# A change to a kernel

A Trainium2 kernel in raw Bass. Each change is traced through the code before it is run; then its result is given, and at the end why.

## The inputs

From the reference program:

~~~python
kernel_name = 'mk_gnn_ffn_d1_gnn_r8_42f988'
_drawn_inputs = setup_inputs
def setup_inputs(seed: int=0):
    np.random.seed(seed)
    _w = jnp.asarray
    def _rec_inputs():
        import jax
        import jax.numpy as jnp
        _gk = jax.random.key(seed)
        x = -0.0006008 + 1.001 * jax.random.normal(jax.random.fold_in(_gk, 1), (6250, 256), jnp.float32)
        src = jax.random.randint(jax.random.fold_in(_gk, 2), (100000,), 0, 6250, jnp.int32)
        dst = jax.random.randint(jax.random.fold_in(_gk, 3), (100000,), 0, 6250, jnp.int32)
        _o = jnp.argsort(dst, stable=True)
        src = src[_o]
        dst = dst[_o]
        return (x, src, dst)
    x, src, dst = _rec_inputs()
    def _L0_gnn_setup():
        import jax, jax.numpy as jnp
        import numpy as np
        N_NODES = 1250
        key = jax.random.key(seed)
        k1, k2, k3, k4 = jax.random.split(key, 4)
        h = jax.random.normal(k1, (N_NODES, 256), dtype=jnp.float32)
        edge_index = jax.random.randint(k2, (2, 40000), 0, N_NODES, dtype=jnp.int64)
        W = jax.random.normal(k3, (256, 512), dtype=jnp.float32) * (1.0 / np.sqrt(512.0))
        b = jax.random.normal(k4, (256,), dtype=jnp.float32) * 0.01
        return {'h': h, 'edge_index': edge_index, 'W': W, 'b': b}
    _L0_gnn_all = _L0_gnn_setup()
    _L0_gnn_in = {k: v for k, v in _L0_gnn_all.items() if k in ('W', 'b')}
    del _L0_gnn_all
    def _L0_ffn_setup():
        import jax, jax.numpy as jnp
        import numpy as np
        E = 8
        K = 2
        D = 256
        H = 512
        DOUT = 256
        EPS = 1e-05
        key = jax.random.key(seed)
        ks = jax.random.split(key, 9)
        s = 0.02
        return {'x': jax.random.normal(ks[0], (4, 1024, D), jnp.float32), 'gamma': 1.0 + 0.05 * jax.random.normal(ks[1], (D,), jnp.float32), 'beta': 0.05 * jax.random.normal(ks[2], (D,), jnp.float32), 'Wr': 0.01 * jax.random.normal(ks[3], (D, E), jnp.float32), 'br': jnp.zeros((E,), jnp.float32), 'W1': s * jax.random.normal(ks[4], (E, D, H), jnp.float32), 'b1': s * jax.random.normal(ks[5], (E, H), jnp.float32), 'W2': s * jax.random.normal(ks[6], (E, H, DOUT), jnp.float32), 'b2': s * jax.random.normal(ks[7], (E, DOUT), jnp.float32)}
    _L0_ffn_all = _L0_ffn_setup()
    _L0_ffn_in = {k: v for k, v in _L0_ffn_all.items() if k in ('gamma', 'beta', 'Wr', 'br', 'W1', 'b1', 'W2', 'b2')}
    del _L0_ffn_all
    return {'x': x, 'src': src, 'dst': dst, 'L0_gnn_W': _L0_gnn_in['W'], 'L0_gnn_b': _L0_gnn_in['b'], 'L0_ffn_gamma': _L0_ffn_in['gamma'], 'L0_ffn_beta': _L0_ffn_in['beta'], 'L0_ffn_Wr': _L0_ffn_in['Wr'], 'L0_ffn_br': _L0_ffn_in['br'], 'L0_ffn_W1': _L0_ffn_in['W1'], 'L0_ffn_b1': _L0_ffn_in['b1'], 'L0_ffn_W2': _L0_ffn_in['W2'], 'L0_ffn_b2': _L0_ffn_in['b2']}
def setup_inputs(seed=0):
    import zlib
    import numpy as np
    out = dict(_drawn_inputs(seed))
    spreads = {'L0_ffn_br': (0.0, 0.1)}
    factors = {'L0_gnn_b': 7.441,
     'L0_ffn_gamma': 7.443,
     'L0_ffn_beta': 6.444,
     'L0_ffn_b1': 8.0,
     'L0_ffn_b2': 5.237}
    for name, (base, spread) in spreads.items():
        noise = np.random.default_rng([zlib.crc32(name.encode()), seed]).standard_normal(out[name].shape)
        drawn = base * np.exp(spread * noise) if base else spread * noise
        out[name] = jnp.asarray(drawn.astype(out[name].dtype))
    for name, factor in factors.items():
        out[name] = (out[name] * factor).astype(out[name].dtype)
    return out
~~~

## The kernel

This version passes the check below. Parts that the changes do not touch are left out, as marked.

~~~python
import concourse.bass as bass
from concourse import mybir
F32 = mybir.dt.float32
BF16 = mybir.dt.bfloat16
I32 = mybir.dt.int32
U32 = mybir.dt.uint32
ALU = mybir.AluOpType
ACT = mybir.ActivationFunctionType
AX_X = mybir.AxisListType.X
ds = bass.ds
P = 128
EPS = 1e-5
class Signal:
    def __init__(self, nc, name):
        self.sem = nc.alloc_semaphore(name)
    def up(self, instruction):
        instruction.then_inc(self.sem, 1)
    def wait(self, engine, item=0):
        if item >= 0:
            engine.wait_ge(self.sem, item + 1)
class Own:
    def __init__(self, nc, name, engine):
        self.sem, self.engine, self.count = nc.alloc_semaphore(name), engine, 0
    def up(self, instruction):
        instruction.then_inc(self.sem, 1)
        self.count += 1
    def settle(self):
        self.engine.wait_ge(self.sem, self.count)
    def then(self, instruction):
        self.up(instruction)
        self.settle()
def build(nc, x, src, dst, gnn_w, gnn_b, gamma, beta, wr, br, w1, b1, w2, b2, out):
    pe, dve, act, pool, sp = nc.tensor, nc.vector, nc.scalar, nc.gpsimd, nc.sync
    N, D = x.shape
    (E,) = src.shape
    X, _, H = w1.shape
    DO = w2.shape[2]
    DC, HC = D // P, H // P
    NT = -(-N // P)
    ET = -(-E // P)
    TAIL = N - (NT - 1) * P
    LB = 7
    NLB = NT // LB
    assert NT == LB * NLB and D == 256 and DO == D and H == 512 and X == 8
    SPR = 17
    STEPS = ET + NT - 1
# ... lines 47 to 52 stand in the diff
    EXTRA = 15
    CLEARED = 21
    BOTH = 2 * SHARED
    TCELLS = CELLS + SHARED
    GB = 8
    GS = -(-TCELLS // GB)
    LAST = GB - 1
    assert BOTH <= GS <= P and LAST * GS <= CELLS
# ... lines 61 to 63 left out
    FULL_FS = FIRSTS - (FG - 1) * FS
    assert FS <= P and 0 < FULL_FS <= FS and NT + 1 <= P
    TABLE = ET + 1
    FULL_ROWS, REST = E // P, E % P
    assert FULL_ROWS == ET - 1 and REST
    NOWHERE = 2 * NT * P
# ... lines 70 to 98 stand in the diff
        return nc.alloc_semaphore(name)
    h_rows = nc.dram_tensor("h_rows", (NT * P, D), F32).ap()
# ... lines 101 to 106 stand in the diff
            n *= s
        v = base[:, offset:offset + n]
        if len(shape) == 2:
            v = v.rearrange("p (a b) -> p a b", a=shape[0])
        if len(shape) == 3:
            v = v.rearrange("p (a b c) -> p a b c", a=shape[0], b=shape[1])
        return v, offset + n
    singles = sb("singles", [65, NT, LINE], I32)
# ... lines 115 to 118 left out
    acc = sb("acc", [P, NT, GW])
    work = sb("work", [P, RING * GW + SPR * P])
    expert_buf = sb("expert_buf", [P, 2 * (ROW + D + H) + DC * H + YB * DO])
    pay = sb("pay", [P, 2, BM, ROW])
    rel = sb("rel", [P, GB * GS], BF16)
    srcs = sb("srcs", [P, GB * GS], I32)
    at_row = sb("at_row", [1, -(-BOTH // SPR), LINE], I32)
# ... lines 126 to 130 left out
    xn_t = sb("xn_t", [P, D])
    ident, ones, iota = sb("ident", [P, P]), sb("ones", [P, P]), sb("iota", [P, P])
    tri_b, ones_b = sb("tri_b", [P, P], BF16), sb("ones_b", [P, P], BF16)
    pcol = sb("pcol", [P, 1])
    base_row = slot_row[:, :, SPR]
    tok, valid = sb("tok", [P, NT]), sb("valid", [P, NT])
    trash = sb("trash", [P, 2, NT])
# ... lines 138 to 143 left out
    carry, qbase = sb("carry", [P, X]), sb("qbase", [P, X])
    served = sb("served", [P, X + 1])
    small = sb("small", [P, 6, BM])
    u1, sd2, rr, nm, dif, half = (small[:, n, :] for n in range(6))
    lg, top = sb("lg", [P, BM, X]), sb("top", [P, BM, X])
    topi = sb("topi", [P, BM, X], U32)
    e12 = sb("e12", [P, BM, 2])
# ... lines 151 to 167 stand in the diff
    pcol_i, step_i, qbase_i, e_idx = sb("pcol_i", [P, 1], I32), sb("step_i", [P, GB], I32), sb("qbase_i", [P, X], I32), sb("e_idx", [P, GB], I32)
    bound = sb("bound", [P, 2])
    xall, o = at(region, 0, NT, D)
    early, o = at(region, 0, SHARED + EXTRA, GW)
    assert o <= X * DC * H + X * HC * DO and SHARED * GW <= NT * D
    w1_sb, o = at(region, 0, X, DC, H)
# ... lines 174 to 212 left out
    before, o = at(pflat, o, 2)
# ... lines 214 to 223 left out
    pad_d, pad_s = pad_d.bitcast(I32), pad_s.bitcast(I32)
    assert o <= 2 * BM * ROW
    grow, o = at(wflat, 0, RING, GW)
    hot, o = at(wflat, o, SPR, P)
    qrow, xt, gel, ysb = [None] * 2, [None] * 2, [None] * 2, [None] * YB
    o = 0
    for h in range(2):
        qrow[h], o = at(eflat, o, ROW)
# ... lines 232 to 234 left out
    for h in range(YB):
        ysb[h], o = at(eflat, o, DO)
    b1_sb = gel[0][0:X, :]
    beta_at = at(gel[1], 0, DC, X * X)[0]
    psum = [nc.alloc_psum_tensor(f"psum{n}", [P, 512], F32) for n in range(8)]
    STEP_BANKS, PAIR, ROUTE, TURN, HID, COUNT = psum[0:3], psum[3], psum[4], psum[5], psum[6], psum[7]
    s_fst, s_dst, s_src, s_pads, s_gw, s_small, s_tail = (sem(n) for n in ("s_fst", "s_dst", "s_src", "s_pads", "s_gw", "s_small", "s_tail"))
    s_x = [sem(f"s_x{b}") for b in range(NLB)]
    s_hst = sem("s_hst")
# ... lines 244 to 254 stand in the diff
    eidx_up, rows_up, wgt_up, step_cols = (Signal(nc, n) for n in ("eidx_up", "rows_up", "wgt_up", "step_cols"))
    ln_var, ln_sd, ln_up, h_up = (Signal(nc, n) for n in ("ln_var", "ln_sd", "ln_up", "h_up"))
    dst_f, src_f, dst_t, src_t, rel_up, srcs_up, ring_ones, acc_zero = (
        Signal(nc, n) for n in ("dst_f", "src_f", "dst_t", "src_t", "rel_up", "srcs_up", "ring_ones", "acc_zero"))
    summed, added, hot_up = Signal(nc, "summed"), Signal(nc, "added"), Signal(nc, "hot_up")
    deg_up, agg_up, pair_up, pair_cp, prod_up, x1_up = (Signal(nc, n) for n in ("deg_up", "agg_up", "pair_up", "pair_cp", "prod_up", "x1_up"))
    var_up, sd_up, rr_up, xn_up = (Signal(nc, n) for n in ("var_up", "sd_up", "rr_up", "xn_up"))
    lt_up, lt_cp, lg_up, dif_up, ex_up, both_up, rank_up, rank_cp, place_up, total_up, list_up = (
# ... lines 263 to 270 stand in the diff
    def upto(n):
        return BOTH + n * (STEPS - BOTH) // NT
    def ends(t):
        return [r for r in range(NT) if upto(r + 1) - 1 == t]
    def behind(t, n, late):
        return [r for r in ends(t - n) if r < NT - 1] + [r for r in ends(t - late) if r == NT - 1]
    def gathered(t):
        return t - SHARED if t >= BOTH else t // 2 if t % 2 == 0 else None
    def place_of(g):
        return early[:, g, :] if g < SHARED + EXTRA else grow[:, (g - SHARED - EXTRA) % RING, :]
    def slot_batch(r):
        return next(b for b in range(NB) if r < BATCHES[b][1])
    GROUPS = [g for b, (lo, hi) in enumerate(BATCHES) for g in ((b, lo, hi - 1), (b, hi - 1, hi)) if g[1] < g[2]]
    def closes(t, n, late):
        return [g for g, (_, _, hi) in enumerate(GROUPS) if upto(hi) - 1 == t - (n if hi < NT else late)]
    def logits_at(t):
        return [r for _, lo, hi in GROUPS for r in range(lo, hi) if upto(hi) - 1 + (13 + 2 * (r - lo) if hi < NT else 5) == t]
    def size(b):
        return BATCHES[b][1] - BATCHES[b][0]
    def after(b, n):
        return upto(BATCHES[b][1]) - 1 + n
    CHOICE = [after(b, 15) for b in range(NB - 1)] + [after(NB - 1, 6)]
    RANKS = [t + 2 for t in CHOICE]
    PLACES = [t + 3 for t in CHOICE[:-1]] + [CHOICE[-1] + 2]
    LISTS = [t + 1 for t in PLACES]
    SCATTER = [t + AHEAD + 2 for t in PLACES]
    SCATTER = [t if t < STEPS else max(p + 1, STEPS) for t, p in zip(SCATTER, PLACES)]
    begin_at = []
    for b in range(NB):
        t = SCATTER[b] + 2 * size(b) + 7 if SCATTER[b] < STEPS else max(PLACES[b] + 8, STEPS + 5)
        for j in range(UPTO[b], UPTO[b + 1]):
            if begin_at:
                t = max(t, begin_at[-1] + (PACE if begin_at[-1] + PACE < STEPS else 3))
            begin_at.append(STEPS if STEPS - CLEAR <= t < STEPS else t)
# ... lines 305 to 323 stand in the diff
        return next(b for b in range(NB) if j < UPTO[b + 1])
    def cell(j):
        return LISTED[batch_of(j)] + j - UPTO[batch_of(j)]
    def experts(engine, name, b):
        n = UPTO[b + 1] - UPTO[b]
        regs = [engine.alloc_register(f"{name}{b}_{i}") for i in range(n)]
        engine.load(regs, ew_i[0:1, LISTED[b]:LISTED[b] + n])
        return [engine.snap(g, donate=True, min_val=0, max_val=X - 1) for g in regs]
    def in_tail(j):
        return begin_at[j] >= STEPS
# ... lines 334 to 347 left out
    def sync_head():
# ... lines 349 to 358 left out
        sp.dma_start(xall[0:TAIL, NT - 1, :], x[(NT - 1) * P:N, :]).then_inc(s_tail, 16)
# ... lines 360 to 365 left out
        sp.dma_start(gb_row, gnn_b.unsqueeze(0)).then_inc(s_small, 16)
# ... lines 367 to 369 left out
        sp.dma_start(br_row, br.unsqueeze(0)).then_inc(s_small, 16)
    COPIED = [[0], [1, 2], [3], [], [], [], [4, 5, 6]]
    def copy_x(b):
        rows = slice(b * LB * P, min((b + 1) * LB * P, N))
        sp.dma_start(x_rows[rows, :], x[rows, :]).then_inc(s_xrows, 16)
    def sync_stream():
        rows_up.wait(sp)
# ... lines 377 to 388 stand in the diff
                    summed.wait(sp, BOTH - 1)
                    sp.dma_start(w1_sb[:, e, :, :], w1[e].rearrange("(c p) h -> p c h", p=P)).then_inc(s_w1, 16)
                if t == BOTH + 46 + 5 * e:
                    summed.wait(sp, BOTH + EXTRA - 1)
                    sp.dma_start(w2_sb[:, e, :, :], w2[e].rearrange("(k p) o -> p k o", p=P)).then_inc(s_w2, 16)
            if t == 30:
                sp.dma_start(b2_bc[:, :, :], b2.unsqueeze(0).broadcast_to([P, X, DO])).then_inc(s_w2, 16)
            for r in [0] if t == -1 else [q + 1 for q in ends(t - 9) if q + 1 < NT]:
                x1_up.wait(sp, r - 1)
# ... lines 398 to 433 stand in the diff
        pads_up.wait(act, 1)
        act.dma_start(fst_i[0:FULL_FS, FG - 1:FG], firsts[(FG - 1) * FS:FIRSTS].unsqueeze(1), allow_slow_non_contiguous=True).then_inc(s_fst, 16)
        full = FULL_ROWS * P
        act.dma_start(comb[0:FULL_ROWS, 0:P], dst[0:full].rearrange("(a b) -> a b", b=P)).then_inc(s_dst, 16)
        act.dma_start(comb[0:FULL_ROWS, P:2 * P], src[0:full].rearrange("(a b) -> a b", b=P)).then_inc(s_src, 16)
        act.dma_start(comb[FULL_ROWS:ET, 0:REST], dst[full:E].unsqueeze(0)).then_inc(s_pads, 16)
        act.dma_start(comb[FULL_ROWS:ET, P:P + REST], src[full:E].unsqueeze(0)).then_inc(s_pads, 16)
        for b in range(NLB):
# ... lines 442 to 444 left out
            for t in range(b * LB, (b + 1) * LB):
                i = act.activation(xall[:, t, :], xall[:, t, :], ACT.Identity, bias=nmr[:, t:t + 1], scale=rstd[:, t:t + 1])
            h_up.up(i)
        consts_up.wait(act)
        acc_zero.up(act.copy(acc[:, CLEARED:NT, :], zcol[:, 0:1].unsqueeze(1).broadcast_to([P, NT - CLEARED, GW])))
    def scalar_stream():
        expert = {}
        for t in range(END):
            for r in behind(t, 1, 1):
# ... lines 454 to 462 left out
            if 169 <= t < 169 + 3 * X and t % 3 == 169 % 3:
                for c in range(DC):
                    i = act.activation(w1_sb[:, (t - 169) // 3, c, :], w1_sb[:, (t - 169) // 3, c, :], ACT.Identity, scale=gam[:, c:c + 1])
                w1_up.up(i)
            for g in closes(t, 10, 2):
                b, lo, hi = GROUPS[g]
                cols = slice(lo - BATCHES[b][0], hi - BATCHES[b][0])
                var_up.wait(act, g)
                sd_up.up(act.activation(sd2[:, cols], u1[:, cols], ACT.Sqrt))
            for g in closes(t, 12, 2):
                b, lo, hi = GROUPS[g]
                rr_up.wait(act, g)
                if b >= 2:
                    act.wait_ge(s_sent[b - 2], 16 * 2 * size(b - 2))
                for r in range(lo, hi):
                    n = r - BATCHES[b][0]
                    xn_up.up(act.activation(pay[:, b % 2, n, 0:D], acc[:, r, 0:D], ACT.Identity, bias=nm[:, n:n + 1], scale=rr[:, n:n + 1]))
            for r in logits_at(t):
# ... lines 481 to 487 stand in the diff
                    continue
                dif_up.wait(act, b)
                n = BATCHES[b][1] - BATCHES[b][0]
                ex_up.up(act.activation(half[:, 0:n], dif[:, 0:n], ACT.Tanh, scale=0.5))
            for j in begins(t):
                if j == 0:
                    w1_up.wait(act, X - 1)
                if j in UPTO:
                    list_up.wait(act, batch_of(j))
                    expert[batch_of(j)] = experts(act, "a", batch_of(j))
                hid_up.wait(act, j - 1)
                e = expert[batch_of(j)][j - UPTO[batch_of(j)]]
                w1c_up.up(act.copy(w1_now, w1_sb[:, ds(e, 1), :, :].rearrange("p a c h -> p (a c) h")))
                qt_up.wait(act, j)
                xt_up.up(act.copy(xt[j % 2], turned(j)[:, 0:D]))
            for j in begins(t - 3):
                hid_up.wait(act, j)
                y_up.wait(act, j - 2)
                e = expert[batch_of(j)][j - UPTO[batch_of(j)]]
# ... lines 507 to 515 stand in the diff
        pool.iota(step_i[:, :], [[GS, GB]], channel_multiplier=1)
        iotas.up(pool.iota(qbase_i[:, :], [[QUEUE, X]], channel_multiplier=0))
        acc_clear.up(pool.memset(acc[:, 0:CLEARED, :], 0.0))
        eidx_up.wait(pool)
        pool.wait_ge(s_dst, 16)
        pool.wait_ge(s_src, 16)
        pool.wait_ge(s_pads, 16 * 6)
        for g in range(GB):
            pool.indirect_dma_start(tab_i[0:GS, g, :], None, comb, bass.IndirectOffsetOnAxis(e_idx[0:GS, g:g + 1], 0)).then_inc(s_tab, 16)
    def gpsimd_stream():
        pool.wait_ge(s_hst, 16 * NLB)
        srcs_up.wait(pool)
        for t in range(END):
            g = gathered(t) if t < STEPS else None
            if g is not None:
                if g >= RING:
                    pool.wait_ge(got[g % RING], 16 * (g // RING))
                if g >= SHARED + EXTRA + RING:
                    summed.wait(pool, t - RING)
                cell_of = CELLS + g if g < SHARED else t
                pool.indirect_dma_start(place_of(g)[:, 0:D], None, h_rows,
                                        bass.IndirectOffsetOnAxis(srcs[:, cell_of:cell_of + 1], 0)).then_inc(got[g % RING], 16)
            for b in range(NB):
                for n in range(2 * size(b)):
# ... lines 540 to 568 stand in the diff
        for side in range(2):
            for g in range(FG):
                i = pe.matmul(psum[0][0:NT, side:side + 1], under[0:FS, g, side:side + NT], ones[0:FS, 0:1], start=(g == 0), stop=(g == FG - 1))
        spread.up(i)
        new_up.wait(pe)
        pe.matmul(psum[7][0:NT, 0:1], tri_b[0:NT, 0:NT], new_b[0:NT, :], start=True, stop=True)
        before_up.up(pe.matmul(psum[7][0:NT, 1:2], ones_b[0:NT, 0:NT], new_b[0:NT, :], start=True, stop=True))
# ... lines 576 to 580 left out
        for g in range(GB):
            cells, part = slice(2 * g, 2 * g + 2), ind[0:NT, g * GS:(g + 1) * GS]
            i = pe.matmul(psum[6][0:GS, cells], part, coef[0:NT, :], start=True, stop=(0 < g < LAST))
            if g == 0:
                pe.matmul(psum[6][0:GS, cells], ind_open[0:NT, :], coef_open[0:NT, :], start=False, stop=False)
                i = pe.matmul(psum[6][0:GS, cells], ind_close[0:NT, :], coef_close[0:NT, :], start=False, stop=True)
# ... lines 587 to 615 left out
    def tensor_stream():
# ... lines 617 to 620 left out
        for t in range(END):
            if t < STEPS:
                r, k = divmod(t, SPR)
                g = gathered(t)
                if g is not None:
                    pe.wait_ge(got[g % RING], 16 * (g // RING + 1))
                if t < BOTH:
# ... lines 628 to 632 left out
                    rows = early[:, ds(pe.snap(places[k], donate=True, min_val=0, max_val=SHARED - 1), 1), :].rearrange("p a c -> p (a c)")
                else:
                    rows = place_of(g)
# ... lines 636 to 639 left out
            for r in behind(t, 3, 1):
                agg_up.wait(pe, r)
                pe.wait_ge(s_own, 32 * (r + 1))
                x1_up.wait(pe, r - 1)
# ... lines 644 to 700 left out
            for j in begins(t - 3):
                w1c_up.wait(pe, j)
                xt_up.wait(pe, j)
                gel_up.wait(pe, hidden_before(j))
# ... lines 705 to 710 left out
            for j in begins(t):
                pe.wait_ge(s_row[j % 2], 16 * (j // 2 + 1))
                xt_up.wait(pe, turned_before(turned(j), j))
                yb_up.wait(pe, result_before(turned(j), t))
                if begin_at[j] >= STEPS:
                    added.wait(pe, STEPS - 1)
# ... lines 717 to 721 left out
            for j in results(t):
                if j == 0:
                    pe.wait_ge(s_w2, 16 * (X + 1))
                if j in UPTO:
                    list_up.wait(pe, batch_of(j))
                    expert[batch_of(j)] = experts(pe, "p", batch_of(j))
                e = expert[batch_of(j)][j - UPTO[batch_of(j)]]
                gel_up.wait(pe, j)
                yb_up.wait(pe, result_before(result_bank(j), t))
                xt_up.wait(pe, turned_before(result_bank(j), sum(1 for b in begin_at if b <= t)))
# ... lines 732 to 753 left out
    def vector_head():
# ... lines 755 to 814 left out
        first = CELLS - LAST * GS
# ... lines 816 to 853 left out
        for part, (lo, hi) in enumerate(((0, 4), (4, GB))):
# ... lines 855 to 857 left out
        for part, (lo, hi) in enumerate(((0, 4), (4, GB))):
# ... lines 859 to 866 left out
    def route_choice(b):
        lo, hi = BATCHES[b]
        n = hi - lo
        lg_up.wait(dve, hi - 1)
        d_own.then(dve.tensor_tensor(lg[:, 0:n, :], ROUTE[:, D:D + n * X].rearrange("p (a b) -> p a b", a=n),
                                     br_bc[:, :].unsqueeze(1).broadcast_to([P, n, X]), ALU.add))
# ... lines 873 to 875 left out
        dif_up.up(dve.tensor_tensor(dif[:, 0:n], top[:, 0:n, 1], top[:, 0:n, 0], ALU.subtract))
# ... lines 877 to 879 left out
        d_own.then(dve.tensor_copy(e12[:, 0:n, :], topi[:, 0:n, 0:2]))
        for s in range(2):
            i = dve.tensor_tensor(pick[:, s, 0:n, :], iota[:, 0:X].unsqueeze(1).broadcast_to([P, n, X]),
                                  e12[:, 0:n, s:s + 1].broadcast_to([P, n, X]), ALU.is_equal)
        d_own.then(i)
        d_own.then(dve.tensor_tensor(both_f[:, 0:n, :], pick[:, 0, 0:n, :], pick[:, 1, 0:n, :], ALU.add))
        both_up.up(dve.tensor_tensor(both[:, 0:n, :], both_f[:, 0:n, :], valid[:, lo:hi].unsqueeze(2).broadcast_to([P, n, X]), ALU.mult))
    def route_places(b):
# ... lines 888 to 900 stand in the diff
        rank_cp.up(dve.tensor_reduce(total[:, :], ROUTE[:, 384:384 + n * X].rearrange("p (a b) -> p b a", a=n), AX_X, ALU.add))
# ... lines 902 to 915 stand in the diff
        d_own.then(dve.tensor_copy(cnt[:, :], cnt_i[:, :]))
        d_own.then(dve.tensor_tensor(avail[:, :], cnt[:, :], served[:, 0:X], ALU.subtract))
        dve.tensor_scalar(jtile[:, 0:n], iota[:, 0:n], served[:, 0:1], None, ALU.add)
        dve.tensor_tensor(steer[:, :], served[:, 1:X + 1], served[:, 0:X], ALU.subtract)
        d_own.then(dve.tensor_tensor_scan(cum[:, :], ones[:, 0:X], avail[:, :], 0.0, ALU.mult, ALU.add))
        dve.tensor_tensor(steer[:, :], steer[:, :], avail[:, :], ALU.subtract)
        d_own.then(dve.tensor_tensor(ge[:, 0:n, :], iota[:, 0:n].unsqueeze(2).broadcast_to([P, n, X]),
                                     cum[:, :].unsqueeze(1).broadcast_to([P, n, X]), ALU.is_ge))
        dve.tensor_reduce(eq_[:, first:first + n], ge[:, 0:n, :], AX_X, ALU.add)
        d_own.then(dve.tensor_tensor(gt[:, 0:n, :], ge[:, 0:n, :], steer[:, :].unsqueeze(1).broadcast_to([P, n, X]), ALU.mult))
        d_own.then(dve.tensor_reduce(live[:, 0:n], gt[:, 0:n, :], AX_X, ALU.add))
        d_own.then(dve.tensor_tensor(jtile[:, 0:n], jtile[:, 0:n], live[:, 0:n], ALU.add))
# ... lines 928 to 949 stand in the diff
        dve.tensor_scalar(trash[:, 1, :], valid[:, :], -1.0, 1.0, ALU.mult, ALU.add)
        d_own.then(dve.tensor_scalar(bound[:, 0:1], pcol[:, :], float(TRASH), None, ALU.add))
        d_own.then(dve.tensor_scalar(trash[:, 0, :], trash[:, 1, :], bound[:, 0:1], None, ALU.mult))
        d_own.then(dve.scalar_tensor_tensor(trash[:, 1, :], trash[:, 1, :], float(P), trash[:, 0, :], ALU.mult, ALU.add))
        acc_zero.wait(dve)
        acc_clear.wait(dve)
        d_own.then(dve.tensor_copy(COUNT[:, 0:P], iota[:, :]))
# ... lines 957 to 959 left out
        for t in range(END):
            r, k = divmod(t, SPR)
            if t < STEPS:
                if k == 0:
                    slot_of = [dve.alloc_register(f"slot{r}_{q}") for q in range(SPR)]
                    dve.load(slot_of, slot_row[0:1, r:r + 1, 0:SPR].rearrange("p a k -> p (a k)"))
                    summed.wait(dve, t - 1)
                    one_hot(HALF, SPR - HALF, t + HALF)
                slot = dve.snap(slot_of[k], donate=True, min_val=0, max_val=NT - 1)
                sums = acc[:, ds(slot, 1), :].rearrange("p a c -> p (a c)")
                summed.wait(dve, t)
# ... lines 971 to 978 left out
            for r in behind(t, 8, 2):
# ... lines 980 to 982 left out
                x1_up.wait(dve, r)
                d_own.then(dve.bn_stats(stats[:, 0, :], acc[:, r, 0:D]))
                d_own.then(dve.bn_aggr(mv[:, r, :], stats[:, 0, :]))
            for g in closes(t, 9, 2):
                b, lo, hi = GROUPS[g]
# ... lines 988 to 990 left out
            for g in closes(t, 11, 2):
                b, lo, hi = GROUPS[g]
                cols = slice(lo - BATCHES[b][0], hi - BATCHES[b][0])
                sd_up.wait(dve, g)
                xn_up.wait(dve, BATCHES[b][0] - 1)
                d_own.then(dve.reciprocal(rr[:, cols], sd2[:, cols]))
                rr_up.up(dve.scalar_tensor_tensor(nm[:, cols], mv[:, lo:hi, 0], -1.0, rr[:, cols], ALU.mult, ALU.mult))
            if t == 30:
                dve.wait_ge(s_small, 16 * 5)
                d_own.then(dve.memset(beta_at[:, :, :], 0.0))
                for c in range(DC):
                    i = dve.tensor_copy(beta_at[:, c, 0:X * X:X + 1], bet[:, c:c + 1].broadcast_to([P, X]))
                beta_up.up(i)
            if t == 87:
                br_mm.wait(dve)
                dve.tensor_copy(br_bc[:, :], TURN[:, 0:X])
                for c in range(DC):
                    i = dve.tensor_scalar(wr_sb[:, c, :], wr_sb[:, c, :], gam[:, c:c + 1], None, ALU.mult)
# ... lines 1009 to 1011 left out
                dve.wait_ge(s_b1, 16)
                b1_up.up(dve.tensor_tensor(b1_sb, b1_sb, HID[0:X, :], ALU.add))
            for b in range(NB):
                if t == CHOICE[b]:
                    route_choice(b)
                if t == PLACES[b]:
# ... lines 1018 to 1042 stand in the diff
    tensor_head()
    vector_head()
    sync_stream()
    scalar_stream()
    gpsimd_stream()
    tensor_stream()
    vector_stream()
_INS = ['x', 'src', 'dst', 'L0_gnn_W', 'L0_gnn_b', 'L0_ffn_gamma', 'L0_ffn_beta', 'L0_ffn_Wr', 'L0_ffn_br',
        'L0_ffn_W1', 'L0_ffn_b1', 'L0_ffn_W2', 'L0_ffn_b2']
def kernel(**inputs):
# ... lines 1053 to 1058 left out
    for name in _INS:
        a = _np.ascontiguousarray(inputs[name])
        arrays[f"in_{name}_dram"] = a
        args.append(nc.dram_tensor(f"in_{name}_dram", a.shape, _mybir.dt.from_np(a.dtype), kind="ExternalInput").ap())
    n, d = inputs['x'].shape
    rows = (-(-n // P) + 1) * P
    args.append(nc.dram_tensor("out_dram", (rows, d), _mybir.dt.float32, kind="ExternalOutput").ap())
# ... lines 1066 to 1068 left out
~~~

## The check

Each version is built for the chip and then run in the instruction-level simulator with its race detector on. The run must end, and the outputs must be finite and agree with the reference within bounds. A version can fail by a data race, a semaphore race, a deadlock, NaN or inf, wrong values, a read of memory that it has not written, or a refusal by the build. The simulator fills memory that was never written with NaN and refuses most reads of bytes that still belong to an earlier tile.

## Change 1, to the kernel above

~~~diff
--- before.py
+++ after.py
@@ -47,6 +47,7 @@
     CELLS = SPR * NT
     assert CELLS - SPR < STEPS <= CELLS
     RING = SPR
+    PAIRS = RING // 2
     HALF = 9
     LINE = 20
     SHARED = NT - 1
@@ -70,29 +71,36 @@
     WHOLE = 512 // SPR * SPR
     GW = D + 1
     BANKS = 3
-    YB = 7
+    YB = 4
     AHEAD = 15
     CLEAR = 15
     FETCH = 6
-    PACE = 6
-    SIZES = [6, 6, 6, 5, 5, 5, 4, 3, 3, 2, 2, 1, 1]
+    PACE = 7
+    SIZES = [6, 6, 6, 5, 5, 5, 4, 6, 4, 1, 1]
     BATCHES = [(sum(SIZES[:b]), sum(SIZES[:b + 1])) for b in range(len(SIZES))]
     BM = max(hi - lo for lo, hi in BATCHES)
     NB = len(BATCHES)
-    assert BATCHES[-1][1] == NT and SIZES[-1] == 1
-    ROW = D + 4
-    QUEUE = (NT + 2) * P
+    FLUSH = 6
+    assert BATCHES[-1][1] == NT and SIZES[-1] == 1 and FLUSH < NB - 2
+    CUT = BATCHES[FLUSH][1]
+    ROW = D
+    QUEUE = (NT + 4) * P
     IDLE = X * QUEUE
     TRASH = IDLE + P
     QROWS = TRASH + 2 * P
-    ALL_TILES = (2 * N + X * (P - 1)) // P
     SHORT = 2 * (NT * P - N) + X * (P - 1)
-    UPTO = [0] + [max(0, -(-(2 * P * hi - SHORT) // P)) for _, hi in BATCHES[:-1]] + [ALL_TILES]
+    def most(nodes):
+        return (2 * nodes + X * (P - 1)) // P
+    def full(slots):
+        return max(0, -(-(2 * P * slots - SHORT) // P))
+    FIRST_TILES = most(CUT * P)
+    ALL_TILES = FIRST_TILES + most(min(N, (NT - CUT) * P))
+    UPTO = [0] + [full(hi) for _, hi in BATCHES[:FLUSH]] + [FIRST_TILES] + [FIRST_TILES + full(hi - CUT) for _, hi in BATCHES[FLUSH + 1:-1]] + [ALL_TILES]
     JB = max(UPTO[b + 1] - UPTO[b] for b in range(NB))
     LISTED = [sum(-(-(UPTO[a + 1] - UPTO[a]) // 4) * 4 for a in range(b)) for b in range(NB + 1)]
     QT = LISTED[NB]
     OUT_ROWS = out.shape[0]
-    assert OUT_ROWS >= N + P and OUT_ROWS >= NT * P
+    assert OUT_ROWS >= NT * P
     def sb(name, shape, dt=F32):
         return nc.alloc_sbuf_tensor(name, shape, dt)
     def sem(name):
@@ -101,6 +109,7 @@
     x_rows = nc.dram_tensor("x_rows", (NT * P, D), F32).ap()
     comb = nc.dram_tensor("comb", (TABLE, 2 * P), I32).ap()
     queue = nc.dram_tensor("queue", (QROWS, ROW), F32).ap()
+    answers = [nc.dram_tensor(f"answers{n}", (tiles * P, D), F32).ap() for n, tiles in enumerate((FIRST_TILES, ALL_TILES - FIRST_TILES))]
     def at(base, offset, *shape):
         n = 1
         for s in shape:
@@ -151,17 +160,16 @@
     pick = sb("pick", [P, 2, BM, X])
     both, both_f = sb("both", [P, BM, X], BF16), sb("both_f", [P, BM, X])
     rank, prod = sb("rank", [P, BM, X]), sb("prod", [P, 2, BM, X])
-    place = sb("place", [P, 2, BM])
-    place_i = sb("place_i", [P, 2, 2, BM], I32)
+    place = sb("place", [P, 2, NT])
+    place_i, block_i = sb("place_i", [P, 2, 2, BM], I32), sb("block_i", [P, 2, BM], I32)
+    block, share, answer_i = sb("block", [P, 2, NT]), sb("share", [P, 2, NT]), sb("answer_i", [P, 2, NT], I32)
     total = sb("total", [P, X])
     cnt, cnt_i, avail, cum, steer = (sb("cnt", [P, X]), sb("cnt_i", [P, X], I32), sb("avail", [P, X]), sb("cum", [P, X]), sb("steer", [P, X]))
     ge, gt = sb("ge", [P, JB, X]), sb("gt", [P, JB, X])
     jtile, live = sb("jtile", [P, JB]), sb("live", [P, JB])
     eq_ = sb("eq_", [P, QT])
+    tile_block, shift, hit, found = sb("tile_block", [P, QT]), sb("shift", [P, QT]), sb("hit", [P, 2, QT]), sb("found", [P, 2])
     off_i, ew_i = sb("off_i", [P, QT], I32), sb("ew_i", [P, QT], I32)
-    wcol = sb("wcol", [P, YB])
-    tok_idx = sb("tok_idx", [P, YB, 2], I32)
-    out_halves = out.rearrange("n (h d) -> (n h) d", h=2)
     pslot_i = sb("pslot_i", [1, X], I32)
     zcol = sb("zcol", [P, 1])
     padrow = sb("padrow", [P, ROW])
@@ -244,11 +252,11 @@
     s_tab, s_xrows, s_w1, s_w2 = sem("s_tab"), sem("s_xrows"), sem("s_w1"), sem("s_w2")
     got = [sem(f"got{k}") for k in range(RING)]
     s_own = sem("s_own")
-    s_out = [sem(f"s_out{b}") for b in range(NB)]
+    s_out = sem("s_out")
     s_sent = [sem(f"s_sent{b}") for b in range(NB)]
     s_pad, s_zero, s_b1 = sem("s_pad"), sem("s_zero"), sem("s_b1")
     s_row = [sem("s_row0"), sem("s_row1")]
-    s_add, s_half = sem("s_add"), [sem("s_half0"), sem("s_half1")]
+    s_answer, s_pair = sem("s_answer"), [sem(f"s_pair{q}") for q in range(PAIRS)]
     iotas, pads_up, tail_up, consts_up, fst_up, diag_up, less_up, ind_up, new_up, before_up = (
         Signal(nc, n) for n in ("iotas", "pads_up", "tail_up", "consts_up", "fst_up", "diag_up", "less_up", "ind_up", "new_up", "before_up"))
     spread, wgt_t, ranked, placed = (Signal(nc, n) for n in ("spread", "wgt_t", "ranked", "placed"))
@@ -263,8 +271,8 @@
         Signal(nc, n) for n in ("lt_up", "lt_cp", "lg_up", "dif_up", "ex_up", "both_up", "rank_up", "rank_cp", "place_up", "total_up", "list_up"))
     beta_up, br_mm, b1_mm, b1_up, b1_t, b1_cp, w1_up, wr_up, padrow_up, zeros_up = (
         Signal(nc, n) for n in ("beta_up", "br_mm", "b1_mm", "b1_up", "b1_t", "b1_cp", "w1_up", "wr_up", "padrow_up", "zeros_up"))
-    qt_up, xt_up, w1c_up, hid_up, gel_up, y_up, row_up, yb_up, ys_up = (
-        Signal(nc, n) for n in ("qt_up", "xt_up", "w1c_up", "hid_up", "gel_up", "y_up", "row_up", "yb_up", "ys_up"))
+    qt_up, xt_up, w1c_up, hid_up, gel_up, y_up, yb_up, answer_up, whole_up = (
+        Signal(nc, n) for n in ("qt_up", "xt_up", "w1c_up", "hid_up", "gel_up", "y_up", "yb_up", "answer_up", "whole_up"))
     acc_clear = Signal(nc, "acc_clear")
     early_ones = Signal(nc, "early_ones")
     d_own, a_own, g_own = Own(nc, "d_own", dve), Own(nc, "a_own", act), Own(nc, "g_own", pool)
@@ -305,19 +313,20 @@
     y_at = []
     for t in begin_at:
         y_at.append(max(t + (9 if t < STEPS else 7), y_at[-1] + 1 if y_at else 0))
-    SENT_AT = []
-    for t in y_at:
-        SENT_AT.append(t + 4 + AHEAD if t + 4 + AHEAD < STEPS else max(t + 5, STEPS + 4, SENT_AT[-1] + 2))
-    WHOLE_ROWS = sum(1 for t in SENT_AT if t < STEPS)
-    END = SENT_AT[-1] + 2
+    BACK = [max(STEPS + 1, y_at[FIRST_TILES - 1] + 4) + 2 * r for r in range(CUT)]
+    BACK += [max(BACK[-1] + 2, y_at[-1] + 4) + 2 * r for r in range(NT - CUT)]
+    END = BACK[-1] + 10
     def begins(t):
         return [j for j in range(ALL_TILES) if begin_at[j] == t]
-    def landed(engine, j):
+    def backs(t):
+        return [r for r in range(NT) if BACK[r] == t]
+    def back(r, s):
+        return grow[:, place_in_ring(STEPS - RING + 2 * (r % PAIRS) + s), 0:D]
+    def place_in_ring(t):
+        return (gathered(t) - SHARED - EXTRA) % RING
+    def answered(engine, j):
         if j >= 0:
-            engine.wait_ge(s_add, 16 * min(j + 1, WHOLE_ROWS))
-        if j >= WHOLE_ROWS:
-            for side in range(2):
-                engine.wait_ge(s_half[side], 16 * (j + 1 - WHOLE_ROWS))
+            engine.wait_ge(s_answer, 16 * (j + 1))
     def results(t):
         return [j for j in range(ALL_TILES) if y_at[j] == t]
     def batch_of(j):
@@ -377,12 +386,11 @@
         dst_t.wait(sp, 1)
         sp.dma_start(b1_sb, b1).then_inc(s_b1, 16)
         zeros_up.wait(sp)
-        sp.dma_start(out[NT * P:NT * P + P, :], xn_t[:, :]).then_inc(s_zero, 16)
         sp.dma_start(x_rows[N:NT * P, :], xn_t[0:NT * P - N, :]).then_inc(s_zero, 16)
         for t in range(-1, END):
             if t == -1:
                 sp.wait_ge(s_xrows, 16 * NLB)
-                sp.wait_ge(s_zero, 32)
+                sp.wait_ge(s_zero, 16)
                 sp.wait_ge(s_hst, 16 * NLB)
             for e in range(X):
                 if t == BOTH + 1 + 5 * e:
@@ -398,36 +406,42 @@
                 row = sp.value_load(base_row[0:1, r:r + 1], min_val=0, max_val=(NT - 1) * P)
                 sp.dma_start(own[:, 0, :], h_rows[ds(row, P), :]).then_inc(s_own, 16)
                 sp.dma_start(own[:, 1, :], x_rows[ds(row, P), :]).then_inc(s_own, 16)
-            for r in behind(t, 9, 3):
-                x1_up.wait(sp, r)
-                row = sp.value_load(base_row[0:1, r:r + 1], min_val=0, max_val=(NT - 1) * P)
-                b = next(b for b in range(NB) if r < BATCHES[b][1])
-                sp.dma_start(out[ds(row, P), :], acc[:, r, 0:D]).then_inc(s_out[b], 16)
             if t == 40:
                 padrow_up.wait(sp)
                 sp.dma_start(queue[IDLE:IDLE + P, :], padrow[:, :]).then_inc(s_pad, 16)
-            if t == LISTS[NB - 2] + 2:
-                list_up.wait(sp, NB - 2)
-                starts = [sp.alloc_register(f"pad{e}") for e in range(X)]
-                sp.load(starts, pslot_i[0:1, 0:X])
-                for g in starts:
-                    row = sp.snap(g, donate=True, min_val=0, max_val=IDLE - 2 * P)
-                    sp.dma_start(queue[ds(row, 2 * P), :].rearrange("(a p) d -> p a d", p=P),
-                                 padrow[:, :].unsqueeze(1).broadcast_to([P, 2, ROW])).then_inc(s_pad, 16)
+            for b, blocks in ((FLUSH, 1), (NB - 2, 2)):
+                if t == LISTS[b] + 2:
+                    list_up.wait(sp, b)
+                    starts = [sp.alloc_register(f"pad{b}_{e}") for e in range(X)]
+                    sp.load(starts, pslot_i[0:1, 0:X])
+                    for g in starts:
+                        row = sp.snap(g, donate=True, min_val=0, max_val=IDLE - 2 * P)
+                        sp.dma_start(queue[ds(row, blocks * P), :].rearrange("(a p) d -> p a d", p=P),
+                                     padrow[:, :].unsqueeze(1).broadcast_to([P, blocks, ROW])).then_inc(s_pad, 16)
             for j in begins(t + FETCH):
                 h, b = j % 2, batch_of(j)
                 if j in UPTO:
                     list_up.wait(sp, b)
-                    sp.wait_ge(s_sent[b], 16 * 2 * (BATCHES[b][1] - BATCHES[b][0]))
+                    for a in range(batch_of(j - 1) + 1 if j else 0, b + 1):
+                        sp.wait_ge(s_sent[a], 16 * 2 * size(a))
+                    if b == FLUSH:
+                        sp.wait_ge(s_pad, 16 * (X + 1))
                     if b == NB - 1:
-                        sp.wait_ge(s_pad, 16 * (X + 1))
+                        sp.wait_ge(s_pad, 16 * (2 * X + 1))
                 qt_up.wait(sp, j - 2)
-                row_up.wait(sp, j - 2)
                 row = sp.value_load(off_i[0:1, cell(j):cell(j) + 1], min_val=0, max_val=IDLE)
                 sp.dma_start(qrow[h], queue[ds(row, P), :]).then_inc(s_row[h], 16)
-        landed(sp, ALL_TILES - 1)
-        for b, (lo, hi) in enumerate(BATCHES):
-            sp.wait_ge(s_out[b], 16 * (hi - lo))
+            for j in results(t - 2):
+                yb_up.wait(sp, j)
+                answered(sp, j - 1)
+                late = j >= FIRST_TILES
+                row = (j - FIRST_TILES * late) * P
+                sp.dma_start(answers[late][row:row + P, :], ysb[j % YB]).then_inc(s_answer, 16)
+            for r in backs(t - 8):
+                whole_up.wait(sp, r)
+                row = sp.value_load(base_row[0:1, r:r + 1], min_val=0, max_val=(NT - 1) * P)
+                sp.dma_start(out[ds(row, P), :], acc[:, r, 0:D]).then_inc(s_out, 16)
+        sp.wait_ge(s_out, 16 * NT)
     def scalar_head():
         firsts = dst[P:E:P]
         act.dma_start(fst_i[0:FS, 0:FG - 1], firsts[0:(FG - 1) * FS].rearrange("(g p) -> p g", p=FS), allow_slow_non_contiguous=True).then_inc(s_fst, 16)
@@ -481,7 +495,7 @@
                 lt_up.wait(act, r)
                 lg_up.wait(act, r - 1)
                 if r == 0:
-                    act.wait_ge(s_zero, 32)
+                    act.wait_ge(s_zero, 16)
                 lt_cp.up(act.copy(xn_t[:, :], ROUTE[:, 0:D]))
             for b in range(NB):
                 if CHOICE[b] + 1 != t:
@@ -507,9 +521,6 @@
                 for k in range(HC):
                     i = act.activation(gel[j % 2][:, k * P:(k + 1) * P], hidden(j)[:, k * P:(k + 1) * P], ACT.Gelu, bias=b1_col[:, ds(e + k * X, 1)])
                 gel_up.up(i)
-            for j in results(t - 2):
-                yb_up.wait(act, j)
-                ys_up.up(act.activation(ysb[j % YB], ysb[j % YB], ACT.Identity, scale=wcol[:, j % YB:j % YB + 1]))
     def gpsimd_head():
         pool.iota(iota_i, [[1, GB * GS]], channel_multiplier=0)
         pool.iota(pcol_i[:, :], [[0, 1]], channel_multiplier=1)
@@ -540,29 +551,24 @@
                     if t == SCATTER[b] + n:
                         if n == 0:
                             place_up.wait(pool, b)
+                            if b == FLUSH + 1:
+                                pool.wait_ge(s_pad, 16 * (X + 1))
                             if b == NB - 1:
-                                pool.wait_ge(s_pad, 16 * (X + 1))
+                                pool.wait_ge(s_pad, 16 * (2 * X + 1))
                         pool.indirect_dma_start(queue, bass.IndirectOffsetOnAxis(place_i[:, b % 2, n % 2, n // 2:n // 2 + 1], 0),
                                                 pay[:, b % 2, n // 2, :], None).then_inc(s_sent[b], 16)
-            for j in [i for i in range(ALL_TILES) if SENT_AT[i] == t]:
-                b = batch_of(j)
-                if j in UPTO:
-                    pool.wait_ge(s_zero, 32)
-                    for a in range(b + 1):
-                        pool.wait_ge(s_out[a], 16 * (BATCHES[a][1] - BATCHES[a][0]))
-                ys_up.wait(pool, j)
-                if j < WHOLE_ROWS:
-                    landed(pool, j - 1)
-                    pool.indirect_dma_start(out, bass.IndirectOffsetOnAxis(tok_idx[:, j % YB, 0:1], 0), ysb[j % YB], None,
-                                            compute_op=ALU.add).then_inc(s_add, 16)
-                else:
-                    if j == WHOLE_ROWS:
-                        landed(pool, j - 1)
-                    for side in range(2):
-                        if j > WHOLE_ROWS:
-                            pool.wait_ge(s_half[side], 16 * (j - WHOLE_ROWS))
-                        pool.indirect_dma_start(out_halves, bass.IndirectOffsetOnAxis(tok_idx[:, j % YB, side:side + 1], 0),
-                                                ysb[j % YB][:, side * P:(side + 1) * P], None, compute_op=ALU.add).then_inc(s_half[side], 16)
+            for r in backs(t):
+                if r == 0:
+                    answered(pool, FIRST_TILES - 1)
+                if r == CUT:
+                    answered(pool, ALL_TILES - 1)
+                if r < PAIRS:
+                    summed.wait(pool, STEPS - RING + 2 * r + 1)
+                whole_up.wait(pool, r - PAIRS)
+                answer_up.wait(pool, r)
+                for s in range(2):
+                    pool.indirect_dma_start(back(r, s), None, answers[r >= CUT],
+                                            bass.IndirectOffsetOnAxis(answer_i[:, s, r:r + 1], 0)).then_inc(s_pair[r % PAIRS], 16)
     def tensor_head():
         consts_up.wait(pe)
         fst_up.wait(pe)
@@ -888,13 +894,8 @@
         lo, hi = BATCHES[b]
         n = hi - lo
         ex_up.wait(dve, b)
-        rows = pay[:, b % 2, 0:n, :]
-        if b >= 2:
-            dve.wait_ge(s_sent[b - 2], 16 * 2 * size(b - 2))
-        dve.tensor_copy(rows[:, :, D:D + 1], tok[:, lo:hi].unsqueeze(2))
-        dve.tensor_copy(rows[:, :, D + 1:D + 2], e12[:, 0:n, 0:1])
-        dve.tensor_scalar(rows[:, :, D + 2:D + 3], half[:, 0:n].unsqueeze(2), -1.0, None, ALU.mult)
-        dve.tensor_scalar(rows[:, :, D + 3:D + 4], half[:, 0:n].unsqueeze(2), 0.5, 0.5, ALU.mult, ALU.add)
+        dve.tensor_scalar(share[:, 0, lo:hi], half[:, 0:n], -0.5, 0.5, ALU.mult, ALU.add)
+        dve.tensor_scalar(share[:, 1, lo:hi], half[:, 0:n], 0.5, 0.5, ALU.mult, ALU.add)
         rank_up.wait(dve, b)
         d_own.then(dve.tensor_tensor(rank[:, 0:n, :], ROUTE[:, 320:320 + n * X].rearrange("p (a b) -> p a b", a=n),
                                      carry[:, :].unsqueeze(1).broadcast_to([P, n, X]), ALU.add))
@@ -902,14 +903,21 @@
         for s in range(2):
             i = dve.tensor_tensor(prod[:, s, 0:n, :], rank[:, 0:n, :], pick[:, s, 0:n, :], ALU.mult)
         d_own.then(i)
-        d_own.then(dve.tensor_reduce(place[:, :, 0:n], prod[:, :, 0:n, :], AX_X, ALU.add))
-        d_own.then(dve.tensor_tensor(place[:, :, 0:n], place[:, :, 0:n], valid[:, lo:hi].unsqueeze(1).broadcast_to([P, 2, n]), ALU.mult))
-        place_up.up(dve.tensor_tensor(place_i[:, b % 2, :, 0:n], place[:, :, 0:n], trash[:, :, lo:hi], ALU.add))
+        d_own.then(dve.tensor_reduce(place[:, :, lo:hi], prod[:, :, 0:n, :], AX_X, ALU.add))
+        d_own.then(dve.tensor_tensor(place[:, :, lo:hi], place[:, :, lo:hi], valid[:, lo:hi].unsqueeze(1).broadcast_to([P, 2, n]), ALU.mult))
+        if b >= 2:
+            dve.wait_ge(s_sent[b - 2], 16 * 2 * size(b - 2))
+        place_up.up(dve.tensor_tensor(place_i[:, b % 2, :, 0:n], place[:, :, lo:hi], trash[:, :, lo:hi], ALU.add))
+        place_up.wait(dve, b)
+        d_own.then(dve.tensor_scalar(block_i[:, :, 0:n], place_i[:, b % 2, :, 0:n], P.bit_length() - 1, None, ALU.arith_shift_right))
+        dve.tensor_copy(block[:, :, lo:hi], block_i[:, :, 0:n])
         d_own.then(dve.tensor_tensor(carry[:, :], carry[:, :], total[:, :], ALU.add))
     def tile_list(b):
         n, first, last = UPTO[b + 1] - UPTO[b], LISTED[b], b == NB - 1
+        if b in (FLUSH, NB - 2):
+            dve.tensor_copy(pslot_i[:, :], carry[0:1, :])
         d_own.then(dve.tensor_tensor(cnt[:, :], carry[:, :], qbase[:, :], ALU.subtract))
-        if last:
+        if last or b == FLUSH:
             d_own.then(dve.tensor_scalar(cnt[:, :], cnt[:, :], float(P - 1), None, ALU.add))
         d_own.then(dve.tensor_copy(cnt_i[:, :], cnt[:, :]))
         d_own.then(dve.tensor_scalar(cnt_i[:, :], cnt_i[:, :], P.bit_length() - 1, None, ALU.arith_shift_right))
@@ -928,22 +936,33 @@
         d_own.then(dve.tensor_scalar(live[:, 0:n], eq_[:, first:first + n], float(X), float(P), ALU.is_lt, ALU.mult))
         d_own.then(dve.tensor_tensor(jtile[:, 0:n], jtile[:, 0:n], live[:, 0:n], ALU.mult))
         d_own.up(dve.scalar_tensor_tensor(off_i[:, first:first + n], eq_[:, first:first + n], float(QUEUE), jtile[:, 0:n], ALU.mult, ALU.add))
+        d_own.up(dve.tensor_scalar(shift[:, first:first + n], iota[:, 0:n], float(P), float((UPTO[b] - (FIRST_TILES if b > FLUSH else 0)) * P), ALU.mult, ALU.add))
+        d_own.settle()
+        dve.tensor_scalar(tile_block[:, first:first + n], off_i[:, first:first + n], 1.0 / P, None, ALU.mult)
+        dve.tensor_tensor(shift[:, first:first + n], shift[:, first:first + n], off_i[:, first:first + n], ALU.subtract)
         d_own.up(dve.tensor_scalar(ew_i[:, first:first + n], eq_[:, first:first + n], float(X - 1), None, ALU.min))
         if not last:
             d_own.then(dve.tensor_tensor(cum[:, :], avail[:, :], cum[:, :], ALU.subtract))
             d_own.then(dve.tensor_scalar(cum[:, :], cum[:, :], float(n), 0.0, ALU.add, ALU.max))
             d_own.then(dve.tensor_tensor(cum[:, :], cum[:, :], avail[:, :], ALU.min))
             d_own.then(dve.tensor_tensor(served[:, 0:X], served[:, 0:X], cum[:, :], ALU.add))
-        if b == NB - 2:
-            d_own.up(dve.tensor_copy(pslot_i[:, :], carry[0:1, :]))
+        if b == FLUSH:
+            d_own.up(dve.scalar_tensor_tensor(carry[:, :], cnt[:, :], float(P), qbase[:, :], ALU.mult, ALU.add))
         d_own.settle()
         list_up.up(dve.memset(zcol[:, 0:1], 0.0))
+    def results_rows(r):
+        cells = slice(0, LISTED[FLUSH + 1]) if r < CUT else slice(LISTED[FLUSH + 1], QT)
+        for s in range(2):
+            i = dve.scalar_tensor_tensor(hit[:, s, cells], tile_block[:, cells], block[:, s, r:r + 1], shift[:, cells], ALU.is_equal, ALU.mult)
+        d_own.then(i)
+        d_own.then(dve.tensor_reduce(found[:, :], hit[:, :, cells], AX_X, ALU.add))
+        answer_up.up(dve.tensor_tensor(answer_i[:, :, r], place[:, :, r], found[:, :], ALU.add))
     def vector_stream():
         expert = {}
+        dve.memset(tile_block[:, :], -1.0)
+        dve.memset(shift[:, :], 0.0)
         zeros_up.up(dve.memset(xn_t[:, :], 0.0))
-        d_own.then(dve.memset(padrow[:, :], 0.0))
-        d_own.then(dve.memset(padrow[:, D + 1:D + 2], -1.0))
-        padrow_up.up(dve.tensor_scalar(padrow[:, D:D + 1], pcol[:, :], float(N), None, ALU.add))
+        padrow_up.up(dve.memset(padrow[:, :], 0.0))
         dve.tensor_copy(qbase[:, :], qbase_i[:, :])
         dve.tensor_copy(carry[:, :], qbase_i[:, :])
         dve.memset(served[:, :], 0.0)
@@ -1018,25 +1037,20 @@
                     route_places(b)
                 if t == LISTS[b]:
                     tile_list(b)
-            for j in begins(t - 1):
-                h = j % 2
-                dve.wait_ge(s_row[h], 16 * (j // 2 + 1))
-                y = j % YB
-                landed(dve, j - YB)
-                if j < WHOLE_ROWS:
-                    dve.tensor_copy(tok_idx[:, y, 0:1], qrow[h][:, D:D + 1])
-                else:
-                    for side in range(2):
-                        dve.tensor_scalar(tok_idx[:, y, side:side + 1], qrow[h][:, D:D + 1], 2.0, float(side), ALU.mult, ALU.add)
-                d_own.then(dve.tensor_scalar(wcol[:, y:y + 1], qrow[h][:, D + 1:D + 2], eq_[:, cell(j):cell(j) + 1], qrow[h][:, D + 2:D + 3], ALU.is_equal, ALU.mult))
-                row_up.up(dve.tensor_scalar(wcol[:, y:y + 1], wcol[:, y:y + 1], qrow[h][:, D + 3:D + 4], None, ALU.add))
+            for r in range(NT):
+                if t == (LISTS[FLUSH] + 2 + 3 * r if r < CUT else LISTS[NB - 1] + 1 + r - CUT):
+                    results_rows(r)
             for j in results(t - 1):
                 if j in UPTO:
                     expert[batch_of(j)] = experts(dve, "v", batch_of(j))
                 e = expert[batch_of(j)][j - UPTO[batch_of(j)]]
                 y_up.wait(dve, j)
-                row_up.wait(dve, j)
+                answered(dve, j - YB)
                 yb_up.up(dve.tensor_tensor(ysb[j % YB], result(j), b2_bc[:, ds(e, 1), :].rearrange("p a o -> p (a o)"), ALU.add))
+            for r in backs(t - 7):
+                dve.wait_ge(s_pair[r % PAIRS], 32 * (r // PAIRS + 1))
+                d_own.then(dve.scalar_tensor_tensor(acc[:, r, 0:D], back(r, 0), share[:, 0, r:r + 1], acc[:, r, 0:D], ALU.mult, ALU.add))
+                whole_up.up(dve.scalar_tensor_tensor(acc[:, r, 0:D], back(r, 1), share[:, 1, r:r + 1], acc[:, r, 0:D], ALU.mult, ALU.add))
     sync_head()
     scalar_head()
     gpsimd_head()
~~~

### Trace

1. Hunks, in order.
 - Constants: `PAIRS`, `YB` 7→4, `PACE` 6→7, `SIZES`, `FLUSH`, `CUT`, `ROW = D`, `QUEUE`, and a two-part `UPTO`.
 - DRAM `answers[0..1]`.
 - SBUF `place` widened; `block_i`, `block`, `share`, `answer_i`, `tile_block`, `shift`, `hit`, `found` added; `wcol`, `tok_idx` dropped.
 - Semaphores: one `s_out`, `s_answer`, `s_pair[8]`, `answer_up`, `whole_up`; `s_add`, `s_half`, `row_up`, `ys_up` dropped.
 - Schedule: `BACK`, `END`.
 - SP: one zero write fewer, pads twice, stores to `answers`, final store to `out`.
 - ACT: scaling of `ysb` removed.
 - Pool: scatter-add replaced by gathers into `grow`.
 - DVE: shares, blocks, shift table, `results_rows`, final combination.

2. Constants. NT=49, ET=782, STEPS=830, BOTH=96. `SIZES` sums to 49, NB=11, and `FLUSH < NB - 2` is 6<9. CUT=37. `FIRST_TILES` = (9472+1016)//128 = 81; the second part is (3072+1016)//128 = 31; ALL_TILES=112. UPTO = 0,4,16,28,38,48,58,81,85,93,95,112, twelve entries. JB=23, QT=124, LISTED[7]=88. BM stays 6, so the ROUTE slices end at 304, 368 and 432, inside the bank.

3. Is every first-part tile served at the flush? The rounded-up counts total at most 81 and 58 are already served, so n=23 covers them. `served` then equals `cnt`, and `carry` becomes `cnt*P + qbase`, block aligned. Batches 7 to 9 use `full(hi - CUT)`, which allows for 22 invalid nodes and eight partial blocks, so they list only full blocks. An expert's queue needs at most about 6250+127+256 rows, under 53*128=6784.

4. Timeline. PLACES[6]=667, LISTS[6]=668, SCATTER[6]=684. Batch 7: PLACES 757, scatters 774..785. Batch 8: PLACES 817, scatters 830..837. Batch 9: CHOICE 829, PLACES 832, LISTS 833, scatters 833 and 834. Batch 10: CHOICE 835, PLACES 837, LISTS 838, scatters from 838. Tile 58 begins at 712, tile 72 at 810, tile 73 at 830, then every 3 steps: 80 at 851, 81 at 854, 111 at 944. y_at[80]=858 and y_at[111]=951. BACK[0]=862, BACK[36]=934, BACK[37]=955, BACK[48]=977, END=987; the last store is at 985, inside the loop.

5. Pads. The first set is issued at t=670 and the fetch of tile 58 waits `16 * (X + 1)` at 706, later on the same queue, so nothing hangs. Batch 7 scatters into rows these pads may touch, and Pool waits 144 first. The second pads, at 835, may overlap the first in DRAM; SP already waited for 144, so they are ordered. Batch 10's scatter waits 272. Fetches of batches 7..9 read full blocks below the pad start. Can the second set's increments meet the first wait? They follow list 9, which follows `s_sent[7]`, which follows Pool's wait for 144.

6. `pslot_i` is written twice. Could the second write overtake SP's first load? DVE's write in `tile_list(9)` follows `route_places(9)`, whose `dve.wait_ge(s_sent[b - 2], ...)` waits for batch 7's scatters, which waited for pads issued after the load. Ordered.

7. `pay` and `place_i`. DVE no longer writes `pay` in `route_places`. ACT's write reaches Pool through `xn_up`, the logits, `lg_up` and `place_up`. The `s_sent[b-2]` wait now stands just before the `place_i` write, the only DVE write that needs it. `block_i` reads `place_i` after `place_up.wait(dve, b)`.

8. Could the new sizes form a cycle at the end? At t=831 ACT waits `s_sent[8]`, so Pool must reach 837. Pool's wait on the way is `place_up` 9, from DVE at 832, needing `ex_up` 9 (ACT at 830) and rank 9 (PE at 831). DVE at 831 needs `sd_up`, which ACT issues before the blocked copy, and `xn_up` item 47, from ACT at 826. None needs the blocked instruction. Pool's wait on 81 answers at 862 comes after all its scatters.

9. Index arithmetic. A live tile has `tile_block = off/128`; `shift = (tile index in part)*128 - off`, so place+shift is the row in `answers`. Idle tiles give block 424 and filler cells -1, while invalid nodes give 425 or 426: none matches a valid node. Invalid nodes get row 0, which is written. Blocks are listed once per part, so the sum has one term. Values stay far below 2^24. `off_i` and the first `shift` are settled before use; `hit` and `found` each settle before their readers.

10. `results_rows` runs at 670+3r for r<37 (last 778), then 839..850, in r order, so `answer_up` counts match. `block` and `place` for r≥37 are complete at 837 and the list at 838.

11. `answers` stores. SP waits `yb_up` j and answer j-1 before each, so only one is in flight on `s_answer` and its counts are exact; the Trainium skill's DMA page warns of exactly this sharing otherwise. DVE reuses `ysb[j % 4]` after answer j-4: tile 77 at DVE 850 against tile 73 at SP 839. No wait points forward.

12. Gathers into the ring. `back(r, s)` takes the places of steps 813..828, sixteen distinct of seventeen; each is last used by its own step. The first eight pairs wait `summed` 814+2r, after both reads. Reuse waits `whole_up` r-8. Both gathers of a pair add to 32 and DVE waits for the full 32*(r//8+1); the next pair on that semaphore starts after that wait. Pool waits for 81 or 112 answers before reading DRAM.

13. Combination. `half` = tanh(dif/2), so shares 0.5-0.5·half and 0.5+0.5·half match the old `wcol`, and `ysb` still includes b2. `acc[:, r, 0:D]` holds x1, the data the old code stored. ACT's read precedes through logits and `lg_up`. The second update settles after the first; SP stores after `whole_up`. Both inputs start at partition 0, so the Vector page's different-quadrant hang cannot apply.

14. Zero write. `s_zero` now totals 16 and the printed waits ask 16. `out` rows past 6272 are unwritten; the return lines are left out. `qrow` is now read only by PE, and `qt_up` j-2 guards it.

15. Build. `assert o <= 2 * BM * ROW` shrinks to 3072 from 3120, and its layout is left out. The flush loads 23 registers per engine where 17 was the largest; DVE holds about 40 with the slot registers. The Trainium skill does not give a register count. SBUF growth is a few hundred bytes, with 768 words freed from `ysb`; the total cannot be formed.

16. Weighing. No printed fault was found. The riskiest new access is the gather into live ring places, closed by `summed.wait(pool, STEPS - RING + 2 * r + 1)` and `whole_up.wait(pool, r - PAIRS)`. The remaining doubt is a build refusal over registers or the hidden assert. The forecast is a pass.

Verdict before the run: it passes the check (chance of passing: 79 in 100).

### Result

The version passed the check. It also gave the right result on a Trainium2 chip.

## Why change 1 passed

A near version failed with a data race:

~~~text
RaceCondition: Single-core race (core 0)
READ(shift) without proper synchronization with prior op WRITE(shift) which is DVE instruction #550, but this READ is only synchronized with DVE instructions through #549.
Prior Instruction I-25392 : DVE TensorScalarPtr out=[dt.float32@shift_set:[[124, 128], [1, 4]]] in=[dt.float32@iota_set:[[128, 128], [1, 4]], 128, 0] op0=AluOpType.mult reverse0=False op1=AluOpType.add reverse1=False apply_transpose=False is_tensor_scalar_addr=False is_scalar_tensor_tensor=False is_tensor_tensor_scan=False negate_second_output=False 
[cut]
~~~

From that version to this one:

~~~diff
--- before.py
+++ after.py
@@ -937,5 +937,5 @@
         d_own.then(dve.tensor_tensor(jtile[:, 0:n], jtile[:, 0:n], live[:, 0:n], ALU.mult))
         d_own.up(dve.scalar_tensor_tensor(off_i[:, first:first + n], eq_[:, first:first + n], float(QUEUE), jtile[:, 0:n], ALU.mult, ALU.add))
-        dve.tensor_scalar(shift[:, first:first + n], iota[:, 0:n], float(P), float((UPTO[b] - (FIRST_TILES if b > FLUSH else 0)) * P), ALU.mult, ALU.add)
+        d_own.up(dve.tensor_scalar(shift[:, first:first + n], iota[:, 0:n], float(P), float((UPTO[b] - (FIRST_TILES if b > FLUSH else 0)) * P), ALU.mult, ALU.add))
         d_own.settle()
         dve.tensor_scalar(tile_block[:, first:first + n], off_i[:, first:first + n], 1.0 / P, None, ALU.mult)
~~~

The easiest place to break was the new `shift` row in `tile_list`. DVE writes it and, with only the `tile_block` write between, reads it back in the subtraction of `off_i`. `d_own.settle()` waits only for the count that `d_own.up` has recorded. Here both the `off_i` write and the first `shift` write carry `d_own.up`, so the settle covers both.

In the near version the `shift` write was bare. The message names WRITE(shift) as DVE #550, with a reader synchronized only through #549. #549 is likely the `off_i` write, and the reader is likely the in-place subtraction. The printed instruction, four elements with 128 and 0, fits batch 0: UPTO[0] is 0 and n is 4. The rule, from the message and the code: program order on DVE does not cover a read after a write, which needs a wait or an explicit drain; for the wait in the settle to cover it, the counted increment must belong to the write or to a later DVE compute instruction that stands before the settle.

The Vector page agrees that DRAIN does not make this safe. It also measured that one intervening DVE op removes the stale read, and the `tile_block` write stands between. Harm on a chip from the near version is therefore unclear, not run.

The other large risk, gathers landing in live ring places, is closed by `summed.wait(pool, STEPS - RING + 2 * r + 1)`, `whole_up.wait(pool, r - PAIRS)` and the full 32 counted per pair.

The trace in hindsight. The forecast was right. Step 9 decided the place the near version broke: "`off_i` and the first `shift` are settled before use". It did so in one clause, without showing that the added `d_own.up` on `shift` is what the settle counts. Steps 11 and 12 closed the answer stores and ring reuse.

Recounted: 81 and 112 tiles, QT 124, BACK[0] 862, END 987, 3072 against 3120. 

Steps 14 and 15 left the return lines, the `pay` layout assert and the register count open. The result settles that this build accepts them and that the output is right.

To carry over. When a change adds a DVE value that a later DVE instruction reads, check that the write itself, or a DVE compute instruction after it, carries an increment counted by the settle between them. A bare write just before `d_own.settle()` is not covered.
